# A change to a kernel

A Trainium2 kernel in raw Bass for eight cores. Each change is traced through the code before it is run; then its result is given, and at the end why.

## The inputs

From the reference program:

~~~python
kernel_name = 'mk_prb_d1_jaxref_1024_58c630'
def setup_inputs(seed: int = 0):
    np.random.seed(seed)
    _w = jnp.asarray
    def _L0_attn_setup():
        import math
        import jax, jax.numpy as jnp
        import numpy as np
        N_HEADS = 16
        D_EMBED = 1024
        key = jax.random.key(seed)
        ks = jax.random.split(key, 5)
        b, l, d = (2, 2048, D_EMBED)
        return {'x': jax.random.normal(ks[0], (b, l, d), dtype=jnp.float32), 'w_in': jax.random.normal(ks[1], (3 * d, d), dtype=jnp.float32) * 0.02, 'b_in': jax.random.normal(ks[2], (3 * d,), dtype=jnp.float32) * 0.02, 'w_out': jax.random.normal(ks[3], (d, d), dtype=jnp.float32) * 0.02, 'b_out': jax.random.normal(ks[4], (d,), dtype=jnp.float32) * 0.02}
    _L0_attn_in = _L0_attn_setup()
    def _L0_ffn_setup():
        import jax, jax.numpy as jnp
        import numpy as np
        TOP_K = 2
        key = jax.random.key(seed)
        ks = jax.random.split(key, 6)
        B, T, H, E, F = (2, 2048, 1024, 8, 4096)
        s = 0.02
        return {'hidden_states': jax.random.normal(ks[0], (B, T, H), dtype=jnp.float32), 'router_w': jax.random.normal(ks[1], (E, H), dtype=jnp.float32) * s, 'w1': jax.random.normal(ks[2], (E, F, H), dtype=jnp.float32) * s, 'b1': jax.random.normal(ks[3], (E, F), dtype=jnp.float32) * s, 'w2': jax.random.normal(ks[4], (E, H, F), dtype=jnp.float32) * s, 'b2': jax.random.normal(ks[5], (E, H), dtype=jnp.float32) * s}
    _L0_ffn_in = _L0_ffn_setup()
    _d = {
        "L0_attn_x": _L0_attn_in["x"],
        "L0_attn_w_in": _L0_attn_in["w_in"],
        "L0_attn_b_in": _L0_attn_in["b_in"],
        "L0_attn_w_out": _L0_attn_in["w_out"],
        "L0_attn_b_out": _L0_attn_in["b_out"],
        "L0_ffn_router_w": _L0_ffn_in["router_w"],
        "L0_ffn_w1": _L0_ffn_in["w1"],
        "L0_ffn_b1": _L0_ffn_in["b1"],
        "L0_ffn_w2": _L0_ffn_in["w2"],
        "L0_ffn_b2": _L0_ffn_in["b2"],
    }
    _x0 = _d["L0_attn_x"]
    _d["L0_attn_x"] = jax.random.normal(jax.random.fold_in(jax.random.key(seed), 1), (8, 2048, 1024), dtype=_x0.dtype)
    del _x0
    return _d
~~~

## The kernel

This version passes the check below. Lines that stand in the diff are not repeated here, as marked.

~~~python
import numpy as np
import concourse.bass as bass
import concourse.mybir as mybir
from concourse.bass_utils import run_bass_kernel_spmd
F32 = mybir.dt.float32
BF16 = mybir.dt.bfloat16
AF = mybir.ActivationFunctionType
ALU = mybir.AluOpType
AX = mybir.AxisListType.X
# ... lines 10 to 59 stand in the diff
    d_bvc = nc.dram_tensor("bvc", [128, NFC], F32, kind="ExternalInput").ap()
    d_wo = nc.dram_tensor("wo", [D, D], F32, kind="ExternalInput").ap()
    d_b2b = nc.dram_tensor("b2b", [E + 1, D], F32, kind="ExternalInput").ap()
    d_rout = nc.dram_tensor("rout", [D, E], F32, kind="ExternalInput").ap()
    d_w1 = nc.dram_tensor("w1r", [E, NF1C, 128, NFC, 128], F32, kind="ExternalInput").ap()
    d_b1c = nc.dram_tensor("b1c", [128, NF1C, E], F32, kind="ExternalInput").ap()
    d_w2 = nc.dram_tensor("w2r", [E, NF1C, 128, D], F32, kind="ExternalInput").ap()
    d_iden = nc.dram_tensor("iden", [128, 128], F32, kind="ExternalInput").ap()
    d_out = nc.dram_tensor("out", [T, D], F32, kind="ExternalOutput").ap()
    A = nc.alloc_sbuf_tensor
    xnF = A("xnF", [128, NFC * T], BF16).ap()
    optF = A("optF", [128, NFC * T], BF16).ap()
    vg = A("vg", [128, 32768], BF16).ap()
    scr = A("scr", [128, 8192], F32).ap()
    xsq = scr[:, 6144:7168]
    mixed = scr
    wvw = A("wvw", [128, 8192], BF16).ap()
    w1sl = wvw[:, 0:4096]
    w2sl = wvw[:, 4096:8192]
    wvf_sl = wvw[:, 6144:8192]
    wo_sb = A("wo_sb", [128, NFC * 1024], BF16).ap()
    x_rot = A("x_rot", [128, 2 * 1024], F32).ap()
    xnt = scr[:, 0:2048]
    wmapE = A("wmapE", [16, T], BF16).ap()
    b2b_sb = A("b2b_sb", [16, D], BF16).ap()
    rout_sb = A("rout_sb", [128, NFC * E], BF16).ap()
    b1c_sb = A("b1c_sb", [128, NF1C * E], F32).ap()
    bvc_sb = A("bvc_sb", [128, NFC], F32).ap()
    iden_f = scr[:, 7168:7296]
# ... lines 89 to 98 stand in the diff
    P67 = nc.alloc_psum_tensor("P67", [128, 1024], F32).ap()
# ... lines 100 to 488 stand in the diff
    w_in = np.asarray(inputs["L0_attn_w_in"], np.float32)
    b_in = np.asarray(inputs["L0_attn_b_in"], np.float32)
    w_out = np.asarray(inputs["L0_attn_w_out"], np.float32)
    b_out = np.asarray(inputs["L0_attn_b_out"], np.float32)
    rw = np.asarray(inputs["L0_ffn_router_w"], np.float32)
    w1 = np.asarray(inputs["L0_ffn_w1"], np.float32)
    b1 = np.asarray(inputs["L0_ffn_b1"], np.float32)
    w2 = np.asarray(inputs["L0_ffn_w2"], np.float32)
    b2 = np.asarray(inputs["L0_ffn_b2"], np.float32)
    Ar = w_in.reshape(NH, 192, D)
    wvf2 = Ar[:, 128:192, :].reshape(D, D).T
    wvf = np.ascontiguousarray(
        wvf2.reshape(NFC, 128, NFC, 128).transpose(2, 0, 1, 3))
    bvc = np.ascontiguousarray(
        b_in.reshape(NH, 192)[:, 128:192].reshape(NFC, 128).T)
    wo = np.ascontiguousarray(w_out.T)
    b2b = np.ascontiguousarray(np.concatenate([b2, b_out[None, :]], axis=0))
    rout = np.ascontiguousarray(rw.T)
    w1r = np.ascontiguousarray(
        w1.reshape(E, NF1C, 128, NFC, 128).transpose(0, 1, 4, 3, 2))
    b1c = np.ascontiguousarray(b1.reshape(E, NF1C, 128).transpose(2, 1, 0))
    w2r = np.ascontiguousarray(w2.reshape(E, D, NF1C, 128).transpose(0, 2, 3, 1))
    iden = np.eye(128, dtype=np.float32)
    return dict(wvf=wvf, bvc=bvc, wo=wo, b2b=b2b, rout=rout,
                w1r=w1r, b1c=b1c, w2r=w2r, iden=iden)
def kernel(**inputs):
    x = np.ascontiguousarray(np.asarray(inputs["L0_attn_x"], np.float32))
    w = _prep(inputs)
    if "nc" not in _CACHE:
        _CACHE["nc"] = build_nc()
    nc = _CACHE["nc"]
    in_maps = [dict(x=np.ascontiguousarray(x[c]), **w) for c in range(8)]
    res = run_bass_kernel_spmd(nc, in_maps, core_ids=list(range(8)))
    return np.stack([np.asarray(res.results[c]["out"]) for c in range(8)], axis=0)
~~~

## The check

Each version is built for the chip and then run in the instruction-level simulator with its race detector on. The run must end, and the outputs must be finite and agree with the reference within bounds. A version can fail by a data race, a semaphore race, a deadlock, NaN or inf, wrong values, a read of memory that it has not written, or a refusal by the build. The simulator fills memory that was never written with NaN and refuses most reads of bytes that still belong to an earlier tile. The race detector takes semaphore waits and drains, with what follows from them, as order. Queue order serves between TensorE's matmuls and transposes, except in the row-tile case below; on another engine it does not order a compute instruction's write after an earlier compute instruction's read, whatever the distance. It also counts as data races, when nothing orders them, two engines on one PSUM bank and 32-partition quadrant, reads included; two matmuls from different row tiles of one tiling mode into one bank and quadrant; and two Pool instructions in which different Q7 cores both read or both write the same 16 partitions, the cores being counted from each operand's start partition. A wait on an engine's compute instruction covers its earlier compute instructions. Most reads of SBUF or PSUM bytes last written under another tensor's name are refused, padding included.

## Change 1, to the kernel above

~~~diff
--- before.py
+++ after.py
@@ -10,50 +10,13 @@
 T = 2048
 D = 1024
 NH = 16
-DH = 64
 E = 8
 F = 4096
 NFC = 8
 NF1C = 32
 NTT = 16
 EPS = 1e-5
-ENGINES = ("tensor", "scalar", "vector", "gpsimd", "sync")
-class Plan:
-    def __init__(self, nc):
-        self.nc = nc
-        self.streams = {e: [] for e in ENGINES}
-        self.sem = {}
-        self.cnt = {}
-        self.waited = {e: {} for e in ENGINES}
-    def mksem(self, *names):
-        for n in names:
-            self.sem[n] = self.nc.alloc_semaphore(n)
-            self.cnt[n] = 0
-    def wait(self, eng, name, val=None):
-        v = self.cnt[name] if val is None else val
-        if v <= 0 or self.waited[eng].get(name, -1) >= v:
-            return
-        self.waited[eng][name] = v
-        s = self.sem[name]
-        self.streams[eng].append(lambda En, s=s, v=v: En.wait_ge(s, v))
-    SELF_SEM = {"vector": "dve", "scalar": "act"}
-    def do(self, eng, fn, inc=None, inc_by=1):
-        own = self.SELF_SEM.get(eng)
-        if own is not None:
-            self.wait(eng, own)
-            if inc is None:
-                inc, inc_by = own, 1
-        if inc is None:
-            self.streams[eng].append(fn)
-            return None
-        self.cnt[inc] += inc_by
-        tok = self.cnt[inc]
-        s = self.sem[inc]
-        self.streams[eng].append(
-            lambda En, fn=fn, s=s, n=inc_by: fn(En).then_inc(s, n)
-        )
-        return tok
-def build_nc(phases="ABC", dbg=False):
+def build_nc():
     nc = bass.Bass("TRN2", target_bir_lowering=False)
     d_x = nc.dram_tensor("x", [T, D], F32, kind="ExternalInput").ap()
     d_wvf = nc.dram_tensor("wvf", [NFC, NFC, 128, 128], F32, kind="ExternalInput").ap()
@@ -89,10 +52,7 @@
     wmap_sb = A("wmap_sb", [128, NTT * E], F32).ap()
     st = scr[:, 7904:7920]
     tsc = scr[:, 7872:7904]
-    if dbg:
-        d_dbg_xnF = nc.dram_tensor("dbg_xnF", [128, NFC * T], F32, kind="ExternalOutput").ap()
-        d_dbg_optF = nc.dram_tensor("dbg_optF", [128, NFC * T], F32, kind="ExternalOutput").ap()
-        d_dbg_wmap = nc.dram_tensor("dbg_wmap", [128, NTT * E], F32, kind="ExternalOutput").ap()
+    eps_col = st[:, 15:16]
     P01 = nc.alloc_psum_tensor("P01", [128, 1024], F32).ap()
     P23 = nc.alloc_psum_tensor("P23", [128, 1024], F32).ap()
     P45 = nc.alloc_psum_tensor("P45", [128, 1024], F32).ap()
@@ -100,389 +60,367 @@
     SP = [P01, P23]
     W2B = [P01[:, 0:512], P01[:, 512:1024], P23[:, 0:512], P23[:, 512:1024],
            P45[:, 0:512], P45[:, 512:1024], P67[:, 0:512], P67[:, 512:1024]]
-    p = Plan(nc)
-    p.mksem("pe", "act", "dve", "dx0", "dx1", "dq0", "dq1", "dw1a", "dw1b",
-            "dw2a", "dw2b", "dw2c", "dw2d", "dcst", "dwv", "dwo", "do0", "do1",
-            "ddbg")
-    DX = ("dx0", "dx1")
-    DQ = ("dq0", "dq1")
-    DW1 = ("dw1a", "dw1b")
-    DW2 = ("dw2a", "dw2b", "dw2c", "dw2d")
-    DO = ("do0", "do1")
-    for fn in (
-        lambda g: g.dma_start(iden_f, d_iden),
-        lambda g: g.dma_start(b2b_sb[0:E + 1, :], d_b2b),
-        lambda g: g.dma_start(rout_sb.rearrange("p (c e) -> p c e", c=NFC),
-                              d_rout.rearrange("(c p) e -> p c e", p=128)),
-        lambda g: g.dma_start(bvc_sb, d_bvc),
-        lambda g: g.dma_start(b1c_sb.rearrange("p (c e) -> p c e", c=NF1C), d_b1c),
-    ):
-        p.do("gpsimd", fn, inc="dcst", inc_by=16)
-    n_cst = p.cnt["dcst"]
-    for fc in range(NFC):
-        p.do("gpsimd", lambda g, fc=fc: g.dma_start(
-            wo_sb[:, fc * 1024:(fc + 1) * 1024], d_wo[fc * 128:(fc + 1) * 128, :]),
-            inc="dwo", inc_by=16)
-    p.do("vector", lambda v: v.memset(wmapE, 1.0))
-    p.do("vector", lambda v: v.memset(st[:, 15:16], EPS))
-    eps_col = st[:, 15:16]
-    DO_B = "B" in phases
-    DO_C = "C" in phases
-    tok_vev = {}
-    tok_vproj = {"last": None}
-    pair_last = {0: None, 1: None}
-    def wait_pair(pidx):
-        if pair_last[pidx] is not None:
-            sem, tok = pair_last[pidx]
-            p.wait("tensor", sem, tok)
-    def set_pair(pidx, sem, tok):
-        pair_last[pidx] = (sem, tok)
-    nqv = {0: 0, 1: 0}
-    tok_vpmm = {}
-    def emit_vproj(ts):
-        for vc in range(NFC):
-            idx = 8 * ts + vc
-            pair = SP[idx % 2]
-            sl = vc % 2
-            prev = (ts, vc - 2) if vc >= 2 else ((ts - 1, 6 + vc) if ts >= 1 else None)
-            if prev is not None:
-                p.wait("gpsimd", "pe", tok_vpmm[prev])
-            nqv[sl] += 1
-            p.do("gpsimd", lambda g, vc=vc, sl=sl: g.dma_start(
-                wvf_sl[:, sl * 1024:(sl + 1) * 1024].rearrange(
-                    "p (c n) -> p c n", c=NFC),
-                d_wvf[vc].rearrange("c p n -> p c n")), inc=DQ[sl], inc_by=16)
-            wait_pair(idx % 2)
-            p.wait("tensor", DQ[sl], 16 * nqv[sl])
-            p.wait("tensor", "dve", tok_xnFev[4 * ts + 3])
-            vps = pair[:, 0:512]
-            for fc in range(NFC):
-                tok = p.do("tensor", lambda t, fc=fc, sl=sl, ts=ts, vps=vps:
-                           t.matmul(
-                    vps,
-                    wvf_sl[:, sl * 1024 + fc * 128: sl * 1024 + (fc + 1) * 128],
-                    xnF[:, fc * T + ts * 512: fc * T + (ts + 1) * 512],
-                    start=(fc == 0), stop=(fc == NFC - 1)),
-                    inc=("pe" if fc == NFC - 1 else None))
-            tok_vpmm[(ts, vc)] = tok
-            p.wait("scalar", "pe", tok)
-            tok_vev[idx] = p.do("scalar", lambda s, vc=vc, ts=ts, vps=vps:
-                                s.activation(
-                optF[:, vc * T + ts * 512: vc * T + (ts + 1) * 512],
-                vps, AF.Identity, bias=bvc_sb[:, vc:vc + 1]), inc="act")
-            set_pair(idx % 2, "act", tok_vev[idx])
-    tok_xnt = {}
-    tok_tr = {}
-    tok_xnFev = {}
-    tok_wmapTev = {}
-    tok_vevac = {}
-    tok_vproj = {}
-    nx = {0: 0, 1: 0}
-    def emit_A(tt):
-        par = tt % 2
-        if tt >= 2:
-            p.wait("sync", "dve", tok_xnt[tt - 2])
-        nx[par] += 1
-        p.do("sync", lambda sy, tt=tt, par=par: sy.dma_start(
-            x_rot[:, par * 1024:(par + 1) * 1024], d_x[tt * 128:(tt + 1) * 128, :]),
-            inc=DX[par], inc_by=16)
-        xt = x_rot[:, par * 1024:(par + 1) * 1024]
-        p.wait("vector", DX[par], 16 * nx[par])
-        if tt >= 2:
-            p.wait("vector", "pe", tok_tr[tt - 2])
-        p.do("vector", lambda v, xt=xt: v.reduce_sum(st[:, 0:1], xt, axis=AX))
-        p.do("vector", lambda v: v.tensor_scalar_mul(st[:, 1:2], st[:, 0:1], 1.0 / D))
-        p.do("vector", lambda v, xt=xt: v.tensor_mul(xsq, xt, xt))
-        p.do("vector", lambda v: v.reduce_sum(st[:, 2:3], xsq, axis=AX))
-        p.do("vector", lambda v: v.tensor_scalar_mul(st[:, 3:4], st[:, 2:3], 1.0 / D))
-        tok_var = p.do("vector", lambda v: v.scalar_tensor_tensor(
-            st[:, 4:5], st[:, 1:2], st[:, 1:2], st[:, 3:4], ALU.mult, ALU.subtract),
-            inc="dve")
-        p.wait("scalar", "dve", tok_var)
-        p.do("scalar", lambda s: s.activation(st[:, 5:6], st[:, 4:5], AF.Ln,
-                                              scale=-1.0, bias=eps_col))
-        tok_rstd = p.do("scalar", lambda s: s.activation(st[:, 6:7], st[:, 5:6],
-                                                         AF.Exp, scale=-0.5),
-                        inc="act")
-        xnt_t = xnt[:, par * 1024:(par + 1) * 1024]
-        p.wait("vector", "act", tok_rstd)
-        tok_xnt[tt] = p.do("vector", lambda v, xt=xt, xnt_t=xnt_t: v.tensor_scalar(
-            xnt_t, xt, st[:, 1:2], st[:, 6:7], ALU.subtract, ALU.mult), inc="dve")
-        p.wait("tensor", "dcst", n_cst)
-        p.wait("tensor", "dve", tok_xnt[tt])
-        if tt >= 1:
-            p.wait("tensor", "dve", tok_xnFev[tt - 1])
-        for fc in range(NFC):
-            tok = p.do("tensor", lambda t, fc=fc, xnt_t=xnt_t: t.transpose(
-                P67[:, fc * 128:(fc + 1) * 128], xnt_t[:, fc * 128:(fc + 1) * 128],
-                iden_f), inc=("pe" if fc == NFC - 1 else None))
-        tok_trans = tok
-        tok_tr[tt] = tok_trans
-        p.wait("vector", "pe", tok_trans)
-        tok_xnFev[tt] = p.do("vector", lambda v, tt=tt: v.tensor_copy(
-            xnF.rearrange("p (c t) -> p c t", c=NFC)[:, :, tt * 128:(tt + 1) * 128],
-            P67.rearrange("p (c t) -> p c t", c=NFC)), inc="dve")
-        logit_ps = P45[:, 0:8]
-        if tt >= 1:
-            p.wait("tensor", "dve", tok_wmapTev[tt - 1])
-        p.wait("tensor", "dve", tok_xnFev[tt])
-        for fc in range(NFC):
-            tok = p.do("tensor", lambda t, fc=fc, tt=tt: t.matmul(
-                logit_ps, xnF[:, fc * T + tt * 128: fc * T + (tt + 1) * 128],
-                rout_sb[:, fc * E:(fc + 1) * E],
-                start=(fc == 0), stop=(fc == NFC - 1)),
-                inc=("pe" if fc == NFC - 1 else None))
-        tok_rmm = tok
-        L, m1, L2, m2 = tsc[:, 0:8], tsc[:, 8:16], tsc[:, 16:24], tsc[:, 24:32]
-        p.wait("vector", "pe", tok_rmm)
-        p.do("vector", lambda v, L=L: v.tensor_copy(L, logit_ps))
-        p.do("vector", lambda v, L=L: v.reduce_max(st[:, 7:8], L, axis=AX))
-        p.do("vector", lambda v, L=L, m1=m1: v.tensor_single_scalar(
-            m1, L, st[:, 7:8], ALU.is_equal))
-        p.do("vector", lambda v, L=L, m1=m1, L2=L2: v.scalar_tensor_tensor(
-            L2, m1, -1e9, L, ALU.mult, ALU.add))
-        p.do("vector", lambda v, L2=L2: v.reduce_max(st[:, 8:9], L2, axis=AX))
-        p.do("vector", lambda v, L2=L2, m2=m2: v.tensor_single_scalar(
-            m2, L2, st[:, 8:9], ALU.is_equal))
-        tok_d = p.do("vector", lambda v: v.tensor_sub(st[:, 9:10], st[:, 8:9],
-                                                      st[:, 7:8]), inc="dve")
-        p.wait("scalar", "dve", tok_d)
-        tok_e = p.do("scalar", lambda s: s.activation(st[:, 10:11], st[:, 9:10],
-                                                      AF.Exp), inc="act")
-        p.wait("vector", "act", tok_e)
-        p.do("vector", lambda v: v.tensor_scalar_add(st[:, 11:12], st[:, 10:11], 1.0))
-        p.do("vector", lambda v: v.reciprocal(st[:, 12:13], st[:, 11:12]))
-        p.do("vector", lambda v: v.tensor_mul(st[:, 13:14], st[:, 10:11], st[:, 12:13]))
-        p.do("vector", lambda v, m2=m2: v.tensor_scalar_mul(m2, m2, st[:, 13:14]))
-        wm = wmap_sb[:, tt * E:(tt + 1) * E]
-        tok_wm = p.do("vector", lambda v, m1=m1, m2=m2, wm=wm: v.scalar_tensor_tensor(
-            wm, m1, st[:, 12:13], m2, ALU.mult, ALU.add), inc="dve")
-        wmT_ps = P45[0:E, 128:256]
-        p.wait("tensor", "dve", tok_wm)
-        tok_wt = p.do("tensor", lambda t, wm=wm: t.transpose(wmT_ps, wm, iden_f),
-                      inc="pe")
-        p.wait("vector", "pe", tok_wt)
-        tok_wmapTev[tt] = p.do("vector", lambda v, tt=tt: v.tensor_copy(
-            wmapE[0:E, tt * 128:(tt + 1) * 128], wmT_ps), inc="dve")
-        if DO_B and tt % 4 == 3:
-            emit_vproj(tt // 4)
-    nw1 = {0: 0, 1: 0}
-    nw2 = {0: 0, 1: 0, 2: 0, 3: 0}
-    tok_w1use = {}
-    tok_w2use = {}
-    tok_oev = {}
-    tok_gelu = {}
-    tok_mix = {}
-    tok_fadd = {}
-    nst = {0: 0, 1: 0}
-    last_sweep = [None]
-    tok_w2_reader = {}
-    def emit_h1_group(half, e, g):
-        sl = g % 2
-        if tok_w1use.get(sl) is not None:
-            p.wait("gpsimd", "pe", tok_w1use[sl])
-        nw1[sl] += 1
-        p.do("gpsimd", lambda gg, e=e, g=g, sl=sl: gg.dma_start(
-            w1sl[:, sl * 2048:(sl + 1) * 2048].rearrange(
-                "p (c m) -> p c m", c=2),
-            d_w1[e, 2 * g:2 * g + 2].rearrange("c p f n -> p c (f n)")),
-            inc=DW1[sl], inc_by=16)
-        for f1c in (2 * g, 2 * g + 1):
-            pair = SP[f1c % 2]
-            p.wait("tensor", DW1[sl], 16 * nw1[sl])
-            wait_pair(f1c % 2)
-            if e == 0 and half == 0:
-                p.wait("tensor", "dve", tok_xnFev[7])
-            if tok_w2_reader.get(f1c) is not None:
-                p.wait("tensor", "pe", tok_w2_reader[f1c])
-            for j in range(2):
-                for fc in range(NFC):
-                    tok = p.do("tensor",
-                               lambda t, fc=fc, f1c=f1c, j=j, sl=sl, half=half,
-                               pair=pair: t.matmul(
-                                   pair[:, j * 512:(j + 1) * 512],
-                                   w1sl[:, sl * 2048 + (f1c % 2) * 1024 +
-                                        fc * 128: sl * 2048 + (f1c % 2) * 1024 +
-                                        fc * 128 + 128],
-                                   xnF[:, fc * T + half * 1024 + j * 512:
-                                       fc * T + half * 1024 + (j + 1) * 512],
-                                   start=(fc == 0), stop=(fc == NFC - 1)),
-                               inc=("pe" if (j == 1 and fc == NFC - 1) else None))
-            tok_w1use[sl] = tok
-            p.wait("scalar", "pe", tok)
-            tok_gelu[(half, e, f1c)] = p.do(
-                "scalar", lambda s, f1c=f1c, e=e, pair=pair: s.activation(
-                    vg[:, f1c * 1024:(f1c + 1) * 1024], pair, AF.Gelu,
-                    bias=b1c_sb[:, f1c * E + e: f1c * E + e + 1]), inc="act")
-            set_pair(f1c % 2, "act", tok_gelu[(half, e, f1c)])
-    def emit_h1(half, e):
-        for g in range(NF1C // 2):
-            emit_h1_group(half, e, g)
-    def emit_outproj(half):
-        p.wait("tensor", "dwo", 16 * NFC)
-        for tl in range(8):
-            tt = half * 8 + tl
-            pair = SP[tl % 2]
-            wait_pair(tl % 2)
-            if tl < 2:
-                p.wait("tensor", "act", tok_optF_all)
-            for fc in range(NFC):
-                for j in range(2):
-                    p.do("tensor", lambda t, fc=fc, tt=tt, j=j, pair=pair: t.matmul(
-                        pair[:, j * 512:(j + 1) * 512],
-                        optF[:, fc * T + tt * 128: fc * T + (tt + 1) * 128],
-                        wo_sb[:, fc * 1024 + j * 512: fc * 1024 + (j + 1) * 512],
-                        start=(fc == 0), stop=False))
-            for j in range(2):
-                tok = p.do("tensor", lambda t, tt=tt, j=j, pair=pair: t.matmul(
-                    pair[:, j * 512:(j + 1) * 512],
-                    wmapE[0:E + 1, tt * 128:(tt + 1) * 128],
-                    b2b_sb[0:E + 1, j * 512:(j + 1) * 512],
-                    start=False, stop=True), inc=("pe" if j == 1 else None))
-            p.wait("vector", "pe", tok)
-            tok_oev[(half, tl)] = p.do("vector", lambda v, tl=tl, pair=pair:
-                                       v.tensor_copy(
-                mixed[:, tl * 1024:(tl + 1) * 1024], pair), inc="dve")
-            set_pair(tl % 2, "dve", tok_oev[(half, tl)])
-    def emit_w2(half, e):
-        for hh in range(2):
-            sweep = (half, e, hh)
-            for g in range(NF1C // 2):
-                sl = g % 4
-                if tok_w2use.get(sl) is not None:
-                    p.wait("gpsimd", "pe", tok_w2use[sl])
-                elif DO_B and sl >= 2:
-                    p.wait("gpsimd", "pe", tok_vpmm[(3, 7)])
-                nw2[sl] += 1
-                p.do("gpsimd", lambda gg, e=e, g=g, hh=hh, sl=sl: gg.dma_start(
-                    w2sl[:, sl * 1024:(sl + 1) * 1024].rearrange(
-                        "p (c n) -> p c n", c=2),
-                    d_w2[e, 2 * g:2 * g + 2, :, hh * 512:(hh + 1) * 512].rearrange(
-                        "c p n -> p c n")),
-                    inc=DW2[sl], inc_by=16)
-                for f1c in (2 * g, 2 * g + 1):
-                    p.wait("tensor", DW2[sl], 16 * nw2[sl])
-                    p.wait("tensor", "act", tok_gelu[(half, e, f1c)])
-                    for tl in range(8):
-                        if f1c == 0:
-                            if tl < 4:
-                                wait_pair(tl // 2)
-                            if last_sweep[0] is not None and \
-                                    (last_sweep[0], tl) in tok_mix:
-                                p.wait("tensor", "dve",
-                                       tok_mix[(last_sweep[0], tl)])
-                            if hh == 0 and tl >= 4 and half == 0 and e == 0:
-                                p.wait("tensor", "dve", tok_wmap_all)
-                                p.wait("tensor", "dve", tok_xnF_all)
-                        want_inc = (f1c == NF1C - 1) or (f1c % 2 == 1 and tl == 7)
-                        tok = p.do("tensor",
-                                   lambda t, f1c=f1c, tl=tl, sl=sl, hh=hh:
-                                   t.matmul(
-                                       W2B[tl],
-                                       vg[:, f1c * 1024 + tl * 128:
-                                          f1c * 1024 + (tl + 1) * 128],
-                                       w2sl[:, sl * 1024 + (f1c % 2) * 512:
-                                            sl * 1024 + (f1c % 2) * 512 + 512],
-                                       start=(f1c == 0), stop=(f1c == NF1C - 1)),
-                                   inc=("pe" if want_inc else None))
-                        if f1c == NF1C - 1:
-                            tt = half * 8 + tl
-                            p.wait("vector", "pe", tok)
-                            tok_mix[(sweep, tl)] = p.do(
-                                "vector",
-                                lambda v, tl=tl, hh=hh, tt=tt, e=e:
-                                v.scalar_tensor_tensor(
-                                    mixed[:, tl * 1024 + hh * 512:
-                                          tl * 1024 + hh * 512 + 512],
-                                    W2B[tl],
-                                    wmap_sb[:, tt * E + e: tt * E + e + 1],
-                                    mixed[:, tl * 1024 + hh * 512:
-                                          tl * 1024 + hh * 512 + 512],
-                                    ALU.mult, ALU.add), inc="dve")
-                            if tl < 4:
-                                set_pair(tl // 2, "dve", tok_mix[(sweep, tl)])
-                        tok_w2use[sl] = tok
-                    tok_w2_reader[f1c] = tok
-            last_sweep[0] = sweep
-    def emit_final(half):
-        for tl in range(8):
-            tt = half * 8 + tl
-            par = tt % 2
-            if nst[par] > 0:
-                p.wait("sync", DO[par], 16 * nst[par])
-            p.wait("sync", "dve", tok_xnt[NTT - 2 + par])
-            if tt >= 2 and (tt - 2) in tok_fadd:
-                p.wait("sync", "dve", tok_fadd[tt - 2])
-            nx[par] += 1
-            p.do("sync", lambda sy, tt=tt, par=par: sy.dma_start(
-                x_rot[:, par * 1024:(par + 1) * 1024],
-                d_x[tt * 128:(tt + 1) * 128, :]), inc=DX[par], inc_by=16)
-            p.wait("vector", DX[par], 16 * nx[par])
-            for hh in range(2):
-                p.wait("vector", "dve", tok_mix[((half, E - 1, hh), tl)])
-            tok_fadd[tt] = p.do("vector", lambda v, par=par, tl=tl: v.tensor_add(
-                x_rot[:, par * 1024:(par + 1) * 1024],
-                mixed[:, tl * 1024:(tl + 1) * 1024],
-                x_rot[:, par * 1024:(par + 1) * 1024]), inc="dve")
-            p.wait("sync", "dve", tok_fadd[tt])
-            nst[par] += 1
-            p.do("sync", lambda sy, tt=tt, par=par: sy.dma_start(
-                d_out[tt * 128:(tt + 1) * 128, :],
-                x_rot[:, par * 1024:(par + 1) * 1024]), inc=DO[par], inc_by=16)
-    for tt in range(8):
-        emit_A(tt)
-    for tt in range(8, NTT):
-        if DO_C:
-            emit_h1_group(0, 0, 2 * (tt - 8))
-            emit_h1_group(0, 0, 2 * (tt - 8) + 1)
-        emit_A(tt)
-    tok_xnF_all = tok_xnFev[NTT - 1]
-    tok_wmap_all = tok_wmapTev[NTT - 1]
-    if DO_B:
-        tok_optF_all = tok_vev[8 * 4 - 1]
-    for half in (range(2) if DO_C else []):
-        if half == 1:
-            emit_h1(1, 0)
-        emit_outproj(half)
-        emit_w2(half, 0)
-        for e in range(1, E):
-            emit_h1(half, e)
-            emit_w2(half, e)
-        emit_final(half)
-    if dbg:
-        p.wait("gpsimd", "dve", p.cnt["dve"])
-        p.wait("gpsimd", "act", p.cnt["act"])
-        p.wait("gpsimd", "pe", p.cnt["pe"])
-        dumps = [(d_dbg_wmap, wmap_sb), (d_dbg_xnF, xnF)]
-        if DO_B:
-            dumps.append((d_dbg_optF, optF))
-        for dst, s_ in dumps:
-            p.do("gpsimd", lambda g, dst=dst, s_=s_: g.dma_start(dst, s_),
-                 inc="ddbg", inc_by=16)
-        p.wait("gpsimd", "ddbg", p.cnt["ddbg"])
-    p.wait("sync", DO[0], 16 * nst[0])
-    p.wait("sync", DO[1], 16 * nst[1])
+    sem = nc.alloc_semaphore
+    dma_const = sem("dma_const")
+    dma_wo = sem("dma_wo")
+    dma_x = [sem("dma_x0"), sem("dma_x1")]
+    dma_wv = [sem("dma_wv0"), sem("dma_wv1")]
+    dma_w1 = [sem("dma_w1a"), sem("dma_w1b")]
+    dma_w2 = [sem("dma_w2a"), sem("dma_w2b"), sem("dma_w2c"), sem("dma_w2d")]
+    dma_out = [sem("dma_out0"), sem("dma_out1")]
+    pe_tr = sem("pe_tr")
+    pe_log = sem("pe_log")
+    pe_wt = sem("pe_wt")
+    pe_v = sem("pe_v")
+    pe_h = sem("pe_h")
+    pe_o = sem("pe_o")
+    pe_w2 = sem("pe_w2")
+    pe_w2t = sem("pe_w2t")
+    v_step = sem("v_step")
+    v_var = sem("v_var")
+    v_xnt = sem("v_xnt")
+    v_xnF = sem("v_xnF")
+    v_gap = sem("v_gap")
+    v_wm = sem("v_wm")
+    v_wmT = sem("v_wmT")
+    v_oev = sem("v_oev")
+    v_mix = sem("v_mix")
+    v_fin = sem("v_fin")
+    a_step = sem("a_step")
+    a_rstd = sem("a_rstd")
+    a_exp = sem("a_exp")
+    a_v = sem("a_v")
+    a_gelu = sem("a_gelu")
+    def n_h(half, e, f1c):
+        return (half * E + e) * NF1C + f1c + 1
+    def n_sweep(half, e, hh):
+        return (half * E + e) * 2 + hh
     with nc.Block() as blk:
         @blk.tensor
-        def _(En):
-            for f in p.streams["tensor"]:
-                f(En)
+        def _(t):
+            freed = [None, None]
+            def wait_pair(i):
+                if freed[i] is not None:
+                    t.wait_ge(*freed[i])
+            def vproj(ts):
+                for vc in range(NFC):
+                    idx = 8 * ts + vc
+                    vps = SP[idx % 2][:, 0:512]
+                    wait_pair(idx % 2)
+                    t.wait_ge(dma_wv[vc % 2], 16 * (idx // 2 + 1))
+                    t.wait_ge(v_xnF, 4 * ts + 4)
+                    for fc in range(NFC):
+                        mm = t.matmul(
+                            vps,
+                            wvf_sl[:, (vc % 2) * 1024 + fc * 128:(vc % 2) * 1024 + (fc + 1) * 128],
+                            xnF[:, fc * T + ts * 512:fc * T + (ts + 1) * 512],
+                            start=(fc == 0), stop=(fc == NFC - 1))
+                    mm.then_inc(pe_v, 1)
+                    freed[idx % 2] = (a_v, idx + 1)
+            def route(tt):
+                xnt_t = xnt[:, (tt % 2) * 1024:(tt % 2 + 1) * 1024]
+                t.wait_ge(dma_const, 16 * 5)
+                t.wait_ge(v_xnt, tt + 1)
+                if tt >= 1:
+                    t.wait_ge(v_xnF, tt)
+                for fc in range(NFC):
+                    mm = t.transpose(P67[:, fc * 128:(fc + 1) * 128],
+                                     xnt_t[:, fc * 128:(fc + 1) * 128], iden_f)
+                mm.then_inc(pe_tr, 1)
+                if tt >= 1:
+                    t.wait_ge(v_wmT, tt)
+                t.wait_ge(v_xnF, tt + 1)
+                for fc in range(NFC):
+                    mm = t.matmul(P45[:, 0:8], xnF[:, fc * T + tt * 128:fc * T + (tt + 1) * 128],
+                                  rout_sb[:, fc * E:(fc + 1) * E],
+                                  start=(fc == 0), stop=(fc == NFC - 1))
+                mm.then_inc(pe_log, 1)
+                t.wait_ge(v_wm, tt + 1)
+                t.transpose(P45[0:E, 128:256], wmap_sb[:, tt * E:(tt + 1) * E],
+                            iden_f).then_inc(pe_wt, 1)
+            def h1_group(half, e, g):
+                it = (half * E + e) * 16 + g
+                for f1c in (2 * g, 2 * g + 1):
+                    pair = SP[f1c % 2]
+                    t.wait_ge(dma_w1[g % 2], 16 * (it // 2 + 1))
+                    wait_pair(f1c % 2)
+                    if half == 0 and e == 0:
+                        t.wait_ge(v_xnF, 8)
+                    if half == 1 and e == 0:
+                        t.wait_ge(v_xnF, NTT)
+                    for j in range(2):
+                        for fc in range(NFC):
+                            w0 = (g % 2) * 2048 + (f1c % 2) * 1024 + fc * 128
+                            x0 = fc * T + half * 1024 + j * 512
+                            mm = t.matmul(pair[:, j * 512:(j + 1) * 512],
+                                          w1sl[:, w0:w0 + 128], xnF[:, x0:x0 + 512],
+                                          start=(fc == 0), stop=(fc == NFC - 1))
+                    mm.then_inc(pe_h, 1)
+                    freed[f1c % 2] = (a_gelu, n_h(half, e, f1c))
+            def outproj(half):
+                t.wait_ge(dma_wo, 16 * NFC)
+                t.wait_ge(a_v, 32)
+                t.wait_ge(v_wmT, NTT)
+                for tl in range(8):
+                    tt = half * 8 + tl
+                    pair = SP[tl % 2]
+                    wait_pair(tl % 2)
+                    for fc in range(NFC):
+                        for j in range(2):
+                            t.matmul(pair[:, j * 512:(j + 1) * 512],
+                                     optF[:, fc * T + tt * 128:fc * T + (tt + 1) * 128],
+                                     wo_sb[:, fc * 1024 + j * 512:fc * 1024 + (j + 1) * 512],
+                                     start=(fc == 0), stop=False)
+                    for j in range(2):
+                        mm = t.matmul(pair[:, j * 512:(j + 1) * 512],
+                                      wmapE[0:E + 1, tt * 128:(tt + 1) * 128],
+                                      b2b_sb[0:E + 1, j * 512:(j + 1) * 512],
+                                      start=False, stop=True)
+                    mm.then_inc(pe_o, 1)
+                    freed[tl % 2] = (v_oev, tt + 1)
+            def w2(half, e):
+                for hh in range(2):
+                    sw = n_sweep(half, e, hh)
+                    for g in range(NF1C // 2):
+                        for f1c in (2 * g, 2 * g + 1):
+                            t.wait_ge(dma_w2[g % 4], 16 * (sw * 4 + g // 4 + 1))
+                            t.wait_ge(a_gelu, n_h(half, e, f1c))
+                            for tl in range(8):
+                                if f1c == 0:
+                                    if tl < 4:
+                                        wait_pair(tl // 2)
+                                    if sw > 0:
+                                        t.wait_ge(v_mix, (sw - 1) * 8 + tl + 1)
+                                mm = t.matmul(
+                                    W2B[tl],
+                                    vg[:, f1c * 1024 + tl * 128:f1c * 1024 + (tl + 1) * 128],
+                                    w2sl[:, (g % 4) * 1024 + (f1c % 2) * 512:
+                                         (g % 4) * 1024 + (f1c % 2) * 512 + 512],
+                                    start=(f1c == 0), stop=(f1c == NF1C - 1))
+                                if f1c == NF1C - 1:
+                                    mm.then_inc(pe_w2t, 1)
+                                elif tl == 7 and f1c % 2 == 1:
+                                    mm.then_inc(pe_w2, 1)
+                    freed[0] = (v_mix, sw * 8 + 2)
+                    freed[1] = (v_mix, sw * 8 + 4)
+            for tt in range(NTT):
+                if tt >= 8:
+                    h1_group(0, 0, 2 * (tt - 8))
+                    h1_group(0, 0, 2 * (tt - 8) + 1)
+                route(tt)
+                if tt % 4 == 3:
+                    vproj(tt // 4)
+            for half in range(2):
+                if half == 1:
+                    for g in range(16):
+                        h1_group(1, 0, g)
+                outproj(half)
+                w2(half, 0)
+                for e in range(1, E):
+                    for g in range(16):
+                        h1_group(half, e, g)
+                    w2(half, e)
         @blk.scalar
-        def _(En):
-            for f in p.streams["scalar"]:
-                f(En)
+        def _(s):
+            def gelu(half, e, f1c):
+                n = n_h(half, e, f1c)
+                s.wait_ge(pe_h, n)
+                if n > NF1C:
+                    prev = (n - 1) // NF1C - 1
+                    if f1c == NF1C - 1:
+                        s.wait_ge(pe_w2t, (prev * 2 + 2) * 8)
+                    else:
+                        s.wait_ge(pe_w2, (prev * 2 + 1) * 15 + f1c // 2 + 1)
+                        if f1c == NF1C - 2:
+                            s.wait_ge(pe_w2t, (prev * 2 + 2) * 8)
+                s.activation(vg[:, f1c * 1024:(f1c + 1) * 1024], SP[f1c % 2], AF.Gelu,
+                             bias=b1c_sb[:, f1c * E + e:f1c * E + e + 1]).then_inc(a_gelu, 1)
+            for tt in range(NTT):
+                if tt >= 8:
+                    for f1c in range(4 * (tt - 8), 4 * (tt - 8) + 4):
+                        gelu(0, 0, f1c)
+                s.wait_ge(v_var, tt + 1)
+                s.activation(st[:, 5:6], st[:, 4:5], AF.Ln, scale=-1.0,
+                             bias=eps_col).then_inc(a_step, 1)
+                s.wait_ge(a_step, tt + 1)
+                s.activation(st[:, 6:7], st[:, 5:6], AF.Exp, scale=-0.5).then_inc(a_rstd, 1)
+                s.wait_ge(v_gap, tt + 1)
+                s.activation(st[:, 10:11], st[:, 9:10], AF.Exp).then_inc(a_exp, 1)
+                if tt % 4 == 3:
+                    ts = tt // 4
+                    for vc in range(NFC):
+                        idx = 8 * ts + vc
+                        s.wait_ge(pe_v, idx + 1)
+                        s.activation(optF[:, vc * T + ts * 512:vc * T + (ts + 1) * 512],
+                                     SP[idx % 2][:, 0:512], AF.Identity,
+                                     bias=bvc_sb[:, vc:vc + 1]).then_inc(a_v, 1)
+            for half in range(2):
+                for e in range(E):
+                    if half == 0 and e == 0:
+                        continue
+                    for f1c in range(NF1C):
+                        gelu(half, e, f1c)
         @blk.vector
-        def _(En):
-            for f in p.streams["vector"]:
-                f(En)
+        def _(v):
+            steps = [0]
+            def step(ins):
+                steps[0] += 1
+                ins.then_inc(v_step, 1)
+                v.wait_ge(v_step, steps[0])
+            step(v.memset(wmapE, 1.0))
+            step(v.memset(eps_col, EPS))
+            L, m1, L2, m2 = tsc[:, 0:8], tsc[:, 8:16], tsc[:, 16:24], tsc[:, 24:32]
+            for tt in range(NTT):
+                xt = x_rot[:, (tt % 2) * 1024:(tt % 2 + 1) * 1024]
+                xnt_t = xnt[:, (tt % 2) * 1024:(tt % 2 + 1) * 1024]
+                v.wait_ge(dma_x[tt % 2], 16 * (tt // 2 + 1))
+                step(v.reduce_sum(st[:, 0:1], xt, axis=AX))
+                step(v.tensor_scalar_mul(st[:, 1:2], st[:, 0:1], 1.0 / D))
+                step(v.tensor_mul(xsq, xt, xt))
+                step(v.reduce_sum(st[:, 2:3], xsq, axis=AX))
+                step(v.tensor_scalar_mul(st[:, 3:4], st[:, 2:3], 1.0 / D))
+                v.scalar_tensor_tensor(st[:, 4:5], st[:, 1:2], st[:, 1:2], st[:, 3:4],
+                                       ALU.mult, ALU.subtract).then_inc(v_var, 1)
+                if tt >= 2:
+                    v.wait_ge(pe_tr, tt - 1)
+                v.wait_ge(a_rstd, tt + 1)
+                v.tensor_scalar(xnt_t, xt, st[:, 1:2], st[:, 6:7], ALU.subtract,
+                                ALU.mult).then_inc(v_xnt, 1)
+                v.wait_ge(pe_tr, tt + 1)
+                v.tensor_copy(
+                    xnF.rearrange("p (c t) -> p c t", c=NFC)[:, :, tt * 128:(tt + 1) * 128],
+                    P67.rearrange("p (c t) -> p c t", c=NFC)).then_inc(v_xnF, 1)
+                v.wait_ge(pe_log, tt + 1)
+                step(v.tensor_copy(L, P45[:, 0:8]))
+                step(v.reduce_max(st[:, 7:8], L, axis=AX))
+                step(v.tensor_single_scalar(m1, L, st[:, 7:8], ALU.is_equal))
+                step(v.scalar_tensor_tensor(L2, m1, -1e9, L, ALU.mult, ALU.add))
+                step(v.reduce_max(st[:, 8:9], L2, axis=AX))
+                step(v.tensor_single_scalar(m2, L2, st[:, 8:9], ALU.is_equal))
+                v.tensor_sub(st[:, 9:10], st[:, 8:9], st[:, 7:8]).then_inc(v_gap, 1)
+                v.wait_ge(a_exp, tt + 1)
+                step(v.tensor_scalar_add(st[:, 11:12], st[:, 10:11], 1.0))
+                step(v.reciprocal(st[:, 12:13], st[:, 11:12]))
+                step(v.tensor_mul(st[:, 13:14], st[:, 10:11], st[:, 12:13]))
+                step(v.tensor_scalar_mul(m2, m2, st[:, 13:14]))
+                v.scalar_tensor_tensor(wmap_sb[:, tt * E:(tt + 1) * E], m1, st[:, 12:13], m2,
+                                       ALU.mult, ALU.add).then_inc(v_wm, 1)
+                v.wait_ge(pe_wt, tt + 1)
+                v.tensor_copy(wmapE[0:E, tt * 128:(tt + 1) * 128],
+                              P45[0:E, 128:256]).then_inc(v_wmT, 1)
+            for half in range(2):
+                for tl in range(8):
+                    if half == 1:
+                        v.wait_ge(v_fin, tl + 1)
+                    else:
+                        v.wait_ge(v_wmT, NTT)
+                    v.wait_ge(pe_o, half * 8 + tl + 1)
+                    v.tensor_copy(mixed[:, tl * 1024:(tl + 1) * 1024],
+                                  SP[tl % 2]).then_inc(v_oev, 1)
+                v.wait_ge(v_oev, half * 8 + 8)
+                for e in range(E):
+                    for hh in range(2):
+                        sw = n_sweep(half, e, hh)
+                        for tl in range(8):
+                            m = mixed[:, tl * 1024 + hh * 512:tl * 1024 + hh * 512 + 512]
+                            tt = half * 8 + tl
+                            v.wait_ge(pe_w2t, sw * 8 + tl + 1)
+                            if e > 0:
+                                v.wait_ge(v_mix, (sw - 2) * 8 + tl + 1)
+                            v.scalar_tensor_tensor(
+                                m, W2B[tl], wmap_sb[:, tt * E + e:tt * E + e + 1], m,
+                                ALU.mult, ALU.add).then_inc(v_mix, 1)
+                last = n_sweep(half, E - 1, 1)
+                for tl in range(8):
+                    tt = half * 8 + tl
+                    par = tt % 2
+                    xr = x_rot[:, par * 1024:(par + 1) * 1024]
+                    v.wait_ge(dma_x[par], 16 * (8 + tt // 2 + 1))
+                    v.wait_ge(v_mix, last * 8 + tl + 1)
+                    v.tensor_add(xr, mixed[:, tl * 1024:(tl + 1) * 1024],
+                                 xr).then_inc(v_fin, 1)
         @blk.gpsimd
-        def _(En):
-            for f in p.streams["gpsimd"]:
-                f(En)
+        def _(g):
+            g.dma_start(iden_f, d_iden).then_inc(dma_const, 16)
+            g.dma_start(b2b_sb[0:E + 1, :], d_b2b).then_inc(dma_const, 16)
+            g.dma_start(rout_sb.rearrange("p (c e) -> p c e", c=NFC),
+                        d_rout.rearrange("(c p) e -> p c e", p=128)).then_inc(dma_const, 16)
+            g.dma_start(bvc_sb, d_bvc).then_inc(dma_const, 16)
+            g.dma_start(b1c_sb.rearrange("p (c e) -> p c e", c=NF1C),
+                        d_b1c).then_inc(dma_const, 16)
+            for fc in range(NFC):
+                g.dma_start(wo_sb[:, fc * 1024:(fc + 1) * 1024],
+                            d_wo[fc * 128:(fc + 1) * 128, :]).then_inc(dma_wo, 16)
+            def load_wv(idx):
+                vc = idx % NFC
+                if idx >= 2:
+                    g.wait_ge(pe_v, idx - 1)
+                g.dma_start(wvf_sl[:, (vc % 2) * 1024:(vc % 2 + 1) * 1024].rearrange(
+                    "p (c n) -> p c n", c=NFC),
+                    d_wvf[vc].rearrange("c p n -> p c n")).then_inc(dma_wv[vc % 2], 16)
+            def load_w1(half, e, gr):
+                it = (half * E + e) * 16 + gr
+                if it >= 2:
+                    g.wait_ge(pe_h, 2 * (it - 1))
+                g.dma_start(w1sl[:, (gr % 2) * 2048:(gr % 2 + 1) * 2048].rearrange(
+                    "p (c m) -> p c m", c=2),
+                    d_w1[e, 2 * gr:2 * gr + 2].rearrange("c p f n -> p c (f n)")).then_inc(
+                        dma_w1[gr % 2], 16)
+            def load_w2(half, e):
+                for hh in range(2):
+                    sw = n_sweep(half, e, hh)
+                    for gr in range(16):
+                        if sw == 0 and gr == 0:
+                            g.wait_ge(pe_v, 32)
+                        if gr >= 4:
+                            g.wait_ge(pe_w2, sw * 15 + gr - 3)
+                        elif sw > 0 and gr < 3:
+                            g.wait_ge(pe_w2, (sw - 1) * 15 + 13 + gr)
+                        elif sw > 0:
+                            g.wait_ge(pe_w2t, sw * 8)
+                        g.dma_start(w2sl[:, (gr % 4) * 1024:(gr % 4 + 1) * 1024].rearrange(
+                            "p (c n) -> p c n", c=2),
+                            d_w2[e, 2 * gr:2 * gr + 2, :, hh * 512:(hh + 1) * 512].rearrange(
+                                "c p n -> p c n")).then_inc(dma_w2[gr % 4], 16)
+            for tt in range(NTT):
+                if tt >= 8:
+                    load_w1(0, 0, 2 * (tt - 8))
+                    load_w1(0, 0, 2 * (tt - 8) + 1)
+                if tt % 4 == 3:
+                    for vc in range(NFC):
+                        load_wv(8 * (tt // 4) + vc)
+            for half in range(2):
+                if half == 1:
+                    for gr in range(16):
+                        load_w1(1, 0, gr)
+                load_w2(half, 0)
+                for e in range(1, E):
+                    for gr in range(16):
+                        load_w1(half, e, gr)
+                    load_w2(half, e)
         @blk.sync
-        def _(En):
-            for f in p.streams["sync"]:
-                f(En)
+        def _(sy):
+            for tt in range(NTT):
+                if tt >= 2:
+                    sy.wait_ge(v_xnt, tt - 1)
+                sy.dma_start(x_rot[:, (tt % 2) * 1024:(tt % 2 + 1) * 1024],
+                             d_x[tt * 128:(tt + 1) * 128, :]).then_inc(dma_x[tt % 2], 16)
+            for tt in range(NTT):
+                par = tt % 2
+                xr = x_rot[:, par * 1024:(par + 1) * 1024]
+                if tt >= 2:
+                    sy.wait_ge(dma_out[par], 16 * (tt // 2))
+                else:
+                    sy.wait_ge(v_xnt, NTT - 1 + par)
+                sy.dma_start(xr, d_x[tt * 128:(tt + 1) * 128, :]).then_inc(dma_x[par], 16)
+                if tt % 2 == 1:
+                    for u in (tt - 1, tt):
+                        sy.wait_ge(v_fin, u + 1)
+                        sy.dma_start(d_out[u * 128:(u + 1) * 128, :],
+                                     x_rot[:, (u % 2) * 1024:(u % 2 + 1) * 1024]).then_inc(
+                                         dma_out[u % 2], 16)
+            sy.wait_ge(dma_out[0], 16 * 8)
+            sy.wait_ge(dma_out[1], 16 * 8)
     return nc
 _CACHE = {}
 def _prep(inputs):
~~~

### Trace

1. The diff, hunk by hunk.
 - Header: `DH`, `ENGINES`, the class `Plan` and the `phases`/`dbg` arguments go. With `Plan` goes the self-wait that `do` put before every Vector and Scalar instruction.
 - Debug tensors go; `eps_col = st[:, 15:16]` moves up.
 - Body: about thirty named semaphores replace `pe`, `act`, `dve` and the DMA ones. Five hand-written engine programs replace the streams. Buffers, PSUM pairs and matmul shapes keep their form.

2. Vector self-order in phase A. Does some write now follow an unordered earlier access? `step` increments `v_step` and waits for it at once, so those instructions are closed. The others:
 - `st[:, 4:5]` bumps `v_var`, then `a_rstd` is awaited, which Scalar reaches only after `v_var`.
 - `xnt_t` bumps `v_xnt`, then `pe_tr` tt+1 is awaited, and PE gives it after `v_xnt` tt+1.
 - The xnF copy is followed by `pe_log`, `st[:, 9:10]` by `a_exp`, and the wmap write by `pe_wt`.
 - The last copy, into `wmapE`, is followed at tt+1 by writes to `st` and `xsq`, which it does not touch.
 
 Each later write is covered.

3. Scalar self-order. Ln writes `st[:, 5:6]`, then `a_step` tt+1 is awaited before Exp reads it. The next Ln waits `v_var` tt+2, and Vector reaches that after waiting `a_rstd` tt+1. This closes. `eps_col` is written under `step` before any `v_var`.

4. P45 and P67 banks. `route(tt)` waits `v_xnF` tt before transposing into P67 and `v_wmT` tt before the logits. It waits `v_wm` tt+1 before the wmap transpose, by which time Vector has copied L out. No two engines are in one bank together, the condition the Trainium skill's PSUM page sets.

5. Pairs P01 and P23. `freed` is updated after each use. At tt=8, pair 0 holds `(a_v, 15)` (idx 14) and pair 1 `(a_v, 16)`. At tt=11, idx 16 finds `(a_gelu, 15)`, for f1c 14. Both match the last evacuation.

6. Weight loads.
 - `load_wv(idx)` waits `pe_v` idx-1, the count after matmul idx-2.
 - `load_w1` group `it` waits 2*(it-1); group it-2 ends at exactly that count.
 - PE gives `pe_w2` when `tl == 7 and f1c % 2 == 1` unless f1c is 31. So f1c = 1, 3, ..., 29 yields 15 per sweep, and `pe_w2t` yields 8.
 - `load_w2`, gr=4 of sweep 0: waits 1, the end of group 0. gr=15: waits 12, group 11. Sweep 1, gr 0: waits 13, group 12; gr 2: 15, group 14; gr 3: `pe_w2t` 8, group 15.
 - Sweep 0 waits `pe_v` 32 before overwriting the `wvf_sl` columns.
 
 All counts agree, and no DMA semaphore has two slots' loads in flight together.

7. Scalar in `gelu`, the waits guarding `vg`. The lines:
 `s.wait_ge(pe_h, n)`, then for n > 32 `prev = (n - 1) // NF1C - 1`; f1c 31 waits `pe_w2t` (prev*2+2)*8; every other f1c waits `pe_w2` at `(prev * 2 + 1) * 15 + f1c // 2 + 1`.
 By hand for half 0, e=1, where prev=0:
 - f1c=0, n=33: 15+0+1 = 16, group 0 of sweep 1. Right.
 - f1c=15: 15+7+1 = 23, group 7. Right.
 - f1c=29: 15+14+1 = 30, group 14, the last of sweep 1. Right.
 - f1c=30, n=63: it is not `NF1C - 1`, so the else branch runs: 15+15+1 = 31. The nested `pe_w2t` wait for 16 comes in addition, after this one.
 
 Two sweeps give 2*15 = 30. So 31 is not among the counts of sweeps 0 and 1; group 15 has no `pe_w2` increment. The first increment to reach 31 is f1c=1, tl=7 of sweep 2.

8. Can sweep 2 reach f1c=1 without gelu 30 of e=1? PE runs all sixteen `h1_group(0, 1, g)` before `w2(0, 1)`. In those, f1c=30 sets `freed[0] = (a_gelu, 63)` and f1c=31 sets `freed[1] = (a_gelu, 64)`. f1c=31 itself waits pair 1, gelu 29, a count of 62, so PE does reach `w2(0, 1)`. There, at hh=0, f1c=0, tl=0, `wait_pair(0)` waits `a_gelu` >= 63. That is the very increment of gelu n=63. PE does not issue the matmul of f1c=1, tl=7 before it passes that wait.
 So Scalar waits `pe_w2` >= 31 with the count at 30, and PE waits `a_gelu` >= 63 with the count at 62. Only PE increments `pe_w2`, and only Scalar increments `a_gelu`. The cycle depends on no timing.

9. Could an earlier fault come first, in half 0, e=0? Here n is at most 32, so `gelu` skips the `vg` waits; `vg` is fresh there.
 - Out-projection: `t.wait_ge(a_v, 32)`, `v_wmT` 16 and `dma_wo` 128 cover optF, wmapE and wo_sb.
 - `mixed` overlays `xnt`, `iden_f`, `st` and `tsc`. Vector waits `v_wmT` 16 and `pe_o`, after the last transpose and the last `a_exp`.
 - Sweep 0: tl 0..3 wait the pair's `v_oev` (7 or 8); tl 4..7 use P45 and P67, whose last reader is behind `v_wmT` 16.
 - The e=0 mix follows `v_oev` 8. Sweep 1 waits `v_mix` tl+1. For e=1, `h1_group` waits `v_mix` 10 and 12, which free banks 0..1 and 2..3.
 
 Nothing is unordered up to the stall.

10. Later places, briefly. In Sync, the second loop loads x_rot after `v_xnt` 15 or 16 and stores after `v_fin`. `v_fin` 1..8 guards `mixed` for half 1. These counts agree, yet half 1 lies behind the stall.

11. Weighing. The one fault found is the value 31 at f1c=30 of expert 1, certain on every schedule. It stops Scalar and PE; Vector then waits at `pe_w2t` 17 and Sync at `v_fin`. The races looked for before it close. The forecast is a deadlock during expert 1 of half 0.

Verdict before the run: it deadlocks (chance of passing: 2 in 100).

### Result

The version deadlocked.

~~~text
DeadlockException: Deadlock detected!
simulate(): machine quiescent with 5 timeline(s) still parked — deadlock:
  Core 0: PE waits for ACT, ACT waits for PE.
  Core 0: PE is stuck at I-2759 (EventSemaphore, just before kernel.py:194): a_gelu (Sem136) is 62 and must be >= 63. ACT I-21287 (Activation, kernel.py:236) would add 1, but comes 2 instructions after I-21285, where ACT is stuck; 449 more instructions would add to it.
  Core 0: ACT is stuck at I-21285 (EventSemaphore, just before kernel.py:236): pe_w2 (Sem120) is 30 and must be >= 31. PE I-2788 (Matmult, kernel.py:194) would add 1, but comes 29 instructions after I-2759, where PE is stuck; 449 more instructions would add to it.
  Core 0: PL is stuck at I-24383 (EventSemaphore, just before kernel.py:381): pe_w2 (Sem120) is 30 and must be >= 31. PE I-2788 (Matmult, kernel.py:194) would add 1, but comes 29 instructions after I-2759, where PE is stuck; 449 more instructions would add to it.
  Core 0: DVE is stuck at I-23398 (EventSemaphore, just before kernel.py:330): pe_w2t (Sem121) is 16 and must be >= 17. PE I-3081 (Matmult, kernel.py:194) would add 1, but comes 322 instructions after I-2759, where PE is stuck; 239 more instructions would add to it.
  Core 0: SP is stuck at I-25819 (EventSemaphore, just before kernel.py:419): v_fin (Sem131) is 0 and must be >= 1. DVE I-23736 (TensorTensor, kernel.py:340) would add 1, but comes 338 instructions after I-23398, where DVE is stuck; 15 more instructions would add to it.
~~~

## Trying a fix

Steps 7 and 8 found it: ACT's I-21285 asks pe_w2 (30) for 31 at f1c 30, while PE's I-2759 asks a_gelu (62) for 63. The repair can guard chunk 30 by pe_w2t alone, since group 15 gives no pe_w2. Pool's 31 is a correct later slot wait.

~~~diff
--- before.py
+++ after.py
@@ -228,10 +228,8 @@
                 if n > NF1C:
                     prev = (n - 1) // NF1C - 1
-                    if f1c == NF1C - 1:
+                    if f1c >= NF1C - 2:
                         s.wait_ge(pe_w2t, (prev * 2 + 2) * 8)
                     else:
                         s.wait_ge(pe_w2, (prev * 2 + 1) * 15 + f1c // 2 + 1)
-                        if f1c == NF1C - 2:
-                            s.wait_ge(pe_w2t, (prev * 2 + 2) * 8)
                 s.activation(vg[:, f1c * 1024:(f1c + 1) * 1024], SP[f1c % 2], AF.Gelu,
                              bias=b1c_sb[:, f1c * E + e:f1c * E + e + 1]).then_inc(a_gelu, 1)
~~~

For expert 1 of half 0, chunk 30 now waits pe_w2t 16, which PE has reached before the expert's h1 groups, and that count follows every read of chunks 30 and 31. Gelu 63 then frees pair 0. The risk is a fault behind the old stall: the half 1 hand-over through v_fin, the x_rot reloads from dma_x 144 on, or a slot count. Recounted, these agree, so a pass is likely. Chance of passing: 92 in 100.

The patched version passed the check.

The run confirms that the stall is gone and that half 1 ends with agreeing outputs; the patched version was not run on a chip. The patch cures the fault and gives up no overlap: before gelu n, `s.wait_ge(pe_h, n)` already awaits a matmul issued after the earlier sweeps' reads of `vg`, so the `pe_w2t` wait adds no order. The printed code shows no second place to mend.

## Why change 1 failed

By the code's own counts, a wait must name a count that can be raised without the waiting instruction. Before the change, each GELU awaited a `pe` token recorded from its own h1 matmul, which the PE issued after all earlier reads of `vg`, so no later sweep could be asked for. A chip would hang too, since the waits are circular whatever the timing (not run).

The trace in hindsight. The forecast was right, by the real cause; steps 7 and 8 decided it.

Two side statements are false. Step 1, "about thirty named semaphores": the code allocates 37. Step 6, "no DMA semaphore has two slots' loads in flight together": `dma_wo` takes eight loads into eight slices of `wo_sb` without a wait between, and `dma_const` five. They are harmless because only the full totals, 128 and 80, are awaited.

Of the waits that step 7 lists as guarding `vg`, the `pe_h` wait alone already covers those reads. The counts in steps 5, 7, 8 and 9 recount correctly. The failing run never reached half 1; the patched version ran through it and passed. No step rested on left-out lines.

To carry over. When tokens from one shared counter are replaced by closed formulas on per-purpose semaphores, evaluate each formula at the last index of a block and compare it with the increments actually issued by then, especially where an if/elif sends some of them to another semaphore.
